# A change to a kernel

A Trainium2 kernel in raw Bass. Each change is traced through the code before it is run; then its result is given, and at the end why.

## The inputs

From the reference program:

~~~python
kernel_name = 'mk_audio_tower_d1_tok_audfeat512_r4_58e2a1'
~~~

The reference program's inputs, by name, type and shape:

~~~text
x: float32 [64, 750, 2]
L0_tok_W: float32 [256, 128]
L0_tok_b: float32 [128]
L0_tok_gamma: float32 [128]
L0_tok_beta: float32 [128]
L0_attn_W_dq: float32 [128, 64]
L0_attn_W_uq: float32 [64, 128]
L0_attn_W_qr: float32 [64, 16]
L0_attn_W_dkv: float32 [128, 85]
L0_attn_W_ukv: float32 [85, 256]
L0_attn_W_kr: float32 [128, 16]
L0_attn_W_o: float32 [128, 128]
L0_attn_q_ln_g: float32 [64]
L0_attn_q_ln_b: float32 [64]
L0_attn_kv_ln_g: float32 [85]
L0_attn_kv_ln_b: float32 [85]
L0_ffn_Wuz: float32 [256, 128]
L0_ffn_buz: float32 [256]
L0_ffn_Wwz: float32 [256, 256]
L0_ffn_bwz: float32 [256]
L0_ffn_Wur: float32 [256, 128]
L0_ffn_bur: float32 [256]
L0_ffn_Wwr: float32 [256, 256]
L0_ffn_bwr: float32 [256]
L0_ffn_Wu: float32 [256, 128]
L0_ffn_bu: float32 [256]
L0_ffn_Ww: float32 [256, 256]
L0_ffn_bw: float32 [256]
L0_ffn_Wo: float32 [128, 256]
L0_ffn_bo: float32 [128]
~~~

## The kernel

This version passes the check below. Parts that the changes do not touch are left out, as marked.

~~~python
from contextlib import ExitStack
import numpy as np
import concourse.bass as bass
from concourse import mybir
F32 = mybir.dt.float32
BF16 = mybir.dt.bfloat16
ALU = mybir.AluOpType
ACT = mybir.ActivationFunctionType
AX_X = mybir.AxisListType.X
B = 64
T = 10
NT = T // 2
D = 128
PATCH = 256
HEADS, DH, R = 8, 16, 2
HD = DH + R
DQ, DKV = D // 2, 2 * D // 3
H = 256
KC = H // 128
SCALE = float(HD) ** -0.5
LOWEST = float(np.finfo(np.float32).min)
EPS_TOK, EPS = 1e-3, 1e-5
TOKW = 0
WDOWN = TOKW + 2 * D
WKR = WDOWN + DQ + DKV
WOUT = WKR + HEADS * R
PACK_A = WOUT + D
WX = 0
WH = WX + 3 * H
WO = WH + 3 * KC * H
BIAS_X = WO + KC * D
BIAS_H = BIAS_X + 3 * KC
PACK_G = BIAS_H + 3 * KC
RG, ZG, CG = range(3)
UPQ = D + HEADS * R + 2 * HEADS * R
ROT = UPQ - D
LATENT = DQ + DKV
GROUPS = [[0], [1, 2], [3, 4]]
GROUP_STAGES = ("proj", "norm_tok", "norm_pre", "x_norm_turn", "down", "norm_down", "down_turn", "up_q")
PART = 3
def parts(j):
    S = 2 * j + 2
    n = -(-S // PART)
    return [(S * i // n, S * (i + 1) // n) for i in range(n)]
def attention(j):
    S = 2 * j + 2
    out = []
    for i, (a, b) in enumerate(parts(j)):
        out.append((("prod", j, i), 0.07 + 0.15 * (b - a), False))
        out.append((("reduce", j, i), 0.07 + 0.15 * (b - a), False))
    out.append((("softmax", j), 0.2 + 0.02 * S, False))
    out.append((("weigh", j), 0.2, True))
    for m in range(2):
        out.append((("mix", j, m), 0.07 + 0.067 * S, m == 0))
    out.append((("mix_norm", j), 0.2, False))
    out.append((("mix_turn", j), 0.0, True))
    out.append((("attn_out", j), 0.0, True))
    out.append((("stats_gru", j), 0.3, True))
    out.append((("norm_gru", j), 0.32, True))
    out.append((("gru_in_turn", j), 0.0, True))
    return out
def order():
    o = [("x_turn", 0)]
    lag = 1
    for n, s in enumerate(GROUP_STAGES):
        o.append((s, 0))
        if n == 0:
            o.append(("x_turn", 1))
        if n >= lag:
            o.append((GROUP_STAGES[n - lag], 1))
    o += [("up_kv", 0)]
    rest = [(s, 1) for s in GROUP_STAGES[len(GROUP_STAGES) - lag:]] + [("up_kv", 1), ("up_kv", 2)]
    rest += [(s, 2) for s in GROUP_STAGES]
    for stage, _, behind in attention(0):
        if behind and rest:
            o.append(rest.pop(0))
        o.append(stage)
    later = [(s, 0.3, True) for s in rest] + [(("up_kv", j), 0.0, False) for j in (3, 4)]
    later = attention(1) + later
    for j in range(2, NT):
        later += attention(j)
    later.reverse()
    def slot(budget):
        first = True
        while later and budget > 0:
            stage, cost, behind = later[-1]
            if behind and not first:
                break
            later.pop()
            o.append(stage)
            budget -= cost
            first = False
    for j in range(NT):
        while any(st == ("gru_in_turn", j) for st, _, _ in later):
            slot(1e9)
        o.append(("gru_x", j))
        for t in (2 * j, 2 * j + 1):
            o.append(("gru_reset", t))
            slot(0.8)
            o.append(("gru_update", t))
            o.append(("gru_candidate", t))
            slot(1.0)
        o.append(("out", j))
    return o
ORDER = order()
KEEP = (8, {})
def audio_tower(nc, x, pack_a, pack_q, pack_kv, rows, pack_g, rope, out):
    with ExitStack() as ctx:
        def sb(name, shape, dt=F32):
            return ctx.enter_context(nc.sbuf_tensor(name, shape, dt))
        def bank(name):
            return ctx.enter_context(nc.psum_tensor(name, [128, 512], F32))
        def sem(name):
            return ctx.enter_context(nc.semaphore(name))
# ... lines 115 to 120 left out
        row_b = sb("row_b", [1, 2 * D])
        gamma_b = sb("gamma_b", [128, 2 * D])
        cs = sb("cs", [128, NT, 2, ROT])
        ident = sb("ident", [128, 128])
        ones = sb("ones", [1, 128])
# ... lines 126 to 130 left out
        hn = sb("hn", [128, NT, D])
        hg = sb("hg", [128, NT, D])
        h1 = sb("h1", [128, NT, D])
        xn = sb("xn", [128, NT, D])
# ... lines 135 to 137 left out
        cn = sb("cn", [128, NT, LATENT])
# ... lines 139 to 145 left out
        prod = sb("prod", [128, T, HEADS, HD])
# ... lines 147 to 152 left out
        prod_v = sb("prod_v", [128, T, HEADS, DH])
# ... lines 154 to 157 left out
        xg = sb("xg", [128, NT, D])
        xgT = sb("xgT", [128, T, B])
        stats = sb("stats", [128, NT, 5, 6])
        mv = sb("mv", [128, NT, 5, 2])
        ve = sb("ve", [128, 5, NT])
        rstd = sb("rstd", [128, 5, NT])
        hs = sb("hs", [128, KC, T, B])
        tr = sb("tr", [128, KC, B])
        tz = sb("tz", [128, KC, B])
        tc = sb("tc", [128, KC, B])
# ... lines 168 to 170 left out
        ot = sb("ot", [128, NT, D])
        o = sb("o", [128, NT, D])
        turn_ps = bank("turn_ps")
        mm_ps = bank("mm_ps")
        kv_ps = bank("kv_ps")
        res_ps = bank("res_ps")
# ... lines 177 to 183 left out
        s_gamma = sem("s_gamma")
# ... lines 185 to 195 left out
        NORMS = ("tok", "pre", "down", "gru")
        s_stats = {n: sem(f"s_stats_{n}") for n in NORMS}
        s_mv = {n: sem(f"s_mv_{n}") for n in NORMS}
        s_ve = {n: sem(f"s_ve_{n}") for n in NORMS}
        s_rstd = {n: sem(f"s_rstd_{n}") for n in NORMS}
        s_hn = sem("s_hn")
        s_hg = sem("s_hg")
        s_h1 = sem("s_h1")
        s_xn = sem("s_xn")
# ... lines 205 to 207 left out
        s_down = sem("s_down")
        s_cn = sem("s_cn")
# ... lines 210 to 215 left out
        s_q_plain = sem("s_q_plain")
        s_rot_parts = sem("s_rot_parts")
        s_q_rot = sem("s_q_rot")
        s_k_rot = sem("s_k_rot")
        s_k = sem("s_k")
        s_v = sem("s_v")
        s_prod = sem("s_prod")
        s_sc = sem("s_sc")
        s_masked = sem("s_masked")
        s_mx = sem("s_mx")
        s_scm = sem("s_scm")
        s_p = sem("s_p")
        s_den = sem("s_den")
        s_rden = sem("s_rden")
        s_prod_v = sem("s_prod_v")
        s_mixed = sem("s_mixed")
# ... lines 232 to 235 left out
        s_h2h = sem("s_h2h")
        s_xg = sem("s_xg")
# ... lines 238 to 250 left out
        s_ot = sem("s_ot")
        s_o = sem("s_o")
        s_stored = sem("s_stored")
        block = ctx.enter_context(nc.Block())
        def w_x(g, m):
            return w_g[:, WX + g * H + m * 128:WX + g * H + (m + 1) * 128]
        def w_h(g, kc, m):
            at = (g * KC + kc) * H + m * 128
            return w_hs[:, at:at + 128]
        def w_o(kc):
            at = 3 * KC * H + kc * D
            return w_hs[:, at:at + D]
        def r_cols(m, t):
            return rz_ps[m][:, (t % 2) * B:(t % 2 + 1) * B]
        def z_cols(m, t):
            return rz_ps[m][:, (2 + t % 2) * B:(3 + t % 2) * B]
        def c_cols(m, t):
            return c_ps[m][:, (t % 2) * B:(t % 2 + 1) * B]
        def parts_done(j):
            return sum(len(parts(i)) for i in range(j))
        def tiles_done(g):
            return GROUPS[g][-1] + 1
        @block.sync
        def _(sp):
            sp.dma_start(x_sb[:, :], x[:, 0:(T + 1) * D]).then_inc(s_x, 16)
            sp.dma_start(gamma_b[:, :], rows[1:2, :].broadcast_to([128, 2 * D])).then_inc(s_gamma, 16)
            sp.dma_start(w_kv[:, :], pack_kv).then_inc(s_wkv, 16)
            sp.dma_start(w_g[:, :], pack_g).then_inc(s_wg, 16)
            for stage, j, *_ in ORDER:
                if stage == "out":
                    sp.wait_ge(s_o, j + 1)
                    for par in range(2):
                        sp.dma_start(out[:, 2 * j + par, :], o[par * B:(par + 1) * B, j, :]).then_inc(s_stored, 16)
            sp.wait_ge(s_stored, 16 * T)
        @block.gpsimd
        def _(pool):
            nc.gpsimd.memset(warm[:, :], 0.0).then_inc(s_warm, 1)
            nc.gpsimd.memset(ident[:, :], 0.0).then_inc(s_const, 1)
            nc.gpsimd.memset(ones[:, :], 1.0).then_inc(s_const, 1)
            nc.gpsimd.memset(minus_half[:, :], -0.5).then_inc(s_const, 1)
            pool.wait_ge(s_const, 3)
            nc.gpsimd.affine_select(out=ident[:, :], in_=ident[:, :], compare_op=ALU.not_equal, fill=1.0, base=0,
                                    pattern=[[-1, 128]], channel_multiplier=1).then_inc(s_ident, 1)
            def group_power(name, at, n, g, eps):
                a, b = GROUPS[g][0], GROUPS[g][-1] + 1
                pool.wait_ge(s_mv[name], n * b)
                nc.gpsimd.tensor_scalar(ve[:, at:at + n, a:b], mv[:, a:b, at:at + n, 1].rearrange("p j n -> p n j"),
                                        1.0, eps, ALU.mult, ALU.add).then_inc(s_ve[name], 1)
                pool.wait_ge(s_ve[name], g + 1)
                half = minus_half[:, 0:n * (b - a)].rearrange("p (n j) -> p n j", n=n)
                nc.gpsimd.tensor_tensor(rstd[:, at:at + n, a:b], ve[:, at:at + n, a:b], half,
                                        ALU.pow).then_inc(s_rstd[name], 1)
            for stage, j, *_ in ORDER:
                a, b = (GROUPS[j][0], GROUPS[j][-1] + 1) if stage in GROUP_STAGES else (j, j + 1)
                if stage == "norm_tok":
                    group_power("tok", 0, 1, j, EPS_TOK)
                if stage == "norm_pre":
                    group_power("pre", 1, 1, j, EPS)
                if stage == "norm_down":
                    group_power("down", 2, 2, j, EPS)
                    if j == 0:
                        pool.wait_ge(s_wg, 16)
                        nc.gpsimd.tensor_scalar(w_hs[:, 0:2 * KC * H], w_g[:, WH:WH + 2 * KC * H], 0.5, 1.0,
                                                ALU.mult, ALU.mult).then_inc(s_scaled, 1)
                        nc.gpsimd.tensor_scalar(w_hs[:, 2 * KC * H:3 * KC * H],
                                                w_g[:, WH + 2 * KC * H:WH + 3 * KC * H], 0.25, 1.0,
                                                ALU.mult, ALU.mult).then_inc(s_scaled, 1)
                        nc.gpsimd.tensor_scalar(w_hs[:, 3 * KC * H:], w_g[:, WO:WO + KC * D], 0.5, 1.0,
                                                ALU.mult, ALU.mult).then_inc(s_scaled, 1)
                if stage == "up_q":
                    pool.wait_ge(s_rot, j + 1)
                    if j == 0:
                        pool.wait_ge(s_rope, 16)
                    nc.gpsimd.tensor_tensor(rot_cos[:, a:b, :], rot[:, a:b, :], cs[:, a:b, 0, :], ALU.mult) \
                        .then_inc(s_rot_parts, 1)
# ... lines 326 to 329 left out
                    for r in range(R):
                        nc.gpsimd.tensor_tensor(dst[:, :, :, r], rots[:, :, :, 1 - r], sins[:, :, :, r], ALU.mult) \
                            .then_inc(s_rot_parts, 1)
                    pool.wait_ge(s_rot_parts, 3 * (j + 1))
                    qr = HEADS * R
                    for i in range(a, b):
                        cos_i, sin_i = rot_cos[:, i, :], rot_sin[:, i, :]
                        nc.gpsimd.tensor_tensor(q[:, i, :, DH:HD], cos_i[:, 0:qr].rearrange("p (h r) -> p h r", r=R),
                                                sin_i[:, 0:qr].rearrange("p (h r) -> p h r", r=R), ALU.add) \
                            .then_inc(s_q_rot, 1)
                        nc.gpsimd.tensor_tensor(k[:, 2 * i:2 * i + 2, :, DH:HD],
                                                cos_i[:, qr:].rearrange("p (s h r) -> p s h r", s=2, r=R),
                                                sin_i[:, qr:].rearrange("p (s h r) -> p s h r", s=2, r=R), ALU.add) \
                            .then_inc(s_k_rot, 1)
                if stage == "weigh":
                    pool.wait_ge(s_p, j + 1)
                    pool.wait_ge(s_v, j + 1)
                    if j:
                        pool.wait_ge(s_mixed, 2 * j)
                    S = 2 * j + 2
                    vs = v[:, 0:S, :, :].rearrange("p s h d -> p (s h) d")
                    ps = p[:, 0:S, :].rearrange("p s h -> p (s h)").unsqueeze(2)
                    nc.gpsimd.tensor_tensor(prod_v[:, 0:S, :, :].rearrange("p s h d -> p (s h) d"), vs,
                                            ps.broadcast_to([128, S * HEADS, DH]), ALU.mult).then_inc(s_prod_v, 1)
                if stage == "stats_gru":
                    pool.wait_ge(s_mv["gru"], j + 1)
                    nc.gpsimd.tensor_scalar(ve[:, 4, j:j + 1], mv[:, j, 4, 1:2], 1.0, EPS, ALU.mult, ALU.add) \
                        .then_inc(s_ve["gru"], 1)
                    pool.wait_ge(s_ve["gru"], j + 1)
                    nc.gpsimd.tensor_tensor(rstd[:, 4, j:j + 1], ve[:, 4, j:j + 1], minus_half[:, 0:1], ALU.pow) \
                        .then_inc(s_rstd["gru"], 1)
        @block.scalar
        def _(act):
            act.dma_start(w_a[:, :], pack_a).then_inc(s_wa, 16)
            act.dma_start(row_b[:, :], rows[0:1, :]).then_inc(s_rows, 16)
            act.dma_start(w_q[:, :], pack_q).then_inc(s_wq, 16)
            act.dma_start(cs[:, :, :, :], rope).then_inc(s_rope, 16)
            act.wait_ge(s_warm, 1)
            nc.scalar.activation(warm[:, :], warm[:, :], ACT.Tanh)
            for stage, j, *_ in ORDER:
                a, b = (GROUPS[j][0], GROUPS[j][-1] + 1) if stage in GROUP_STAGES else (j, j + 1)
                n = b - a
                if stage == "x_turn":
                    act.wait_ge(s_xT_ps, j + 1)
                    if j == 0:
                        nc.scalar.copy(xT[:, 0:3 * B], turn_ps[:, 0:3 * B]).then_inc(s_xT, 1)
                    else:
                        nc.scalar.copy(xT[:, 3 * B:], kv_ps[:, 0:(T - 2) * B]).then_inc(s_xT, 1)
                if stage == "x_norm_turn":
                    act.wait_ge(s_xnT_ps, j + 1)
                    nc.scalar.copy(xnT[:, a:b, :].rearrange("p j c -> p (j c)"), turn_ps[:, 0:n * D]).then_inc(s_xnT, 1)
                    nc.scalar.copy(xnT2[:, a:b, :, :].rearrange("p j s (e b) -> p (j s) e b", e=2),
                                   turn_ps[:, 0:n * D].rearrange("p (s b) -> p s b", b=B).unsqueeze(2)
                                   .broadcast_to([128, 2 * n, 2, B])).then_inc(s_xnT2, 1)
                if stage == "down_turn":
                    act.wait_ge(s_cT_ps, j + 1)
                    if j == 0:
                        act.wait_ge(s_wq, 16)
                        act.wait_ge(s_wkv, 16)
                    nc.scalar.activation(cqT[:, a:b, :].rearrange("p j c -> p (j c)"), turn_ps[0:DQ, 0:n * D],
                                         ACT.Identity, bias=w_q[:, D + HEADS * R + 1:D + HEADS * R + 2],
                                         scale=w_q[:, D + HEADS * R:D + HEADS * R + 1]).then_inc(s_cqT, 1)
                    nc.scalar.activation(ckvT[:, a:b, :, :].rearrange("p j s (e b) -> p (j s) e b", e=2),
                                         turn_ps[0:DKV, n * D:2 * n * D].rearrange("p (s b) -> p s b", b=B)
# ... lines 394 to 408 left out
                if stage == "softmax":
# ... lines 410 to 413 left out
                    S = 2 * j + 2
# ... lines 415 to 421 left out
                if stage == "gru_in_turn":
                    act.wait_ge(s_xgT_ps, j + 1)
                    nc.scalar.copy(xgT[:, 2 * j:2 * j + 2, :],
                                   turn_ps[:, 0:D].rearrange("p (s b) -> p s b", s=2)).then_inc(s_xgT, 1)
                t = j
                if stage == "gru_reset" and t:
                    for m in range(KC):
                        act.wait_ge(s_r_ps[m], t)
                        nc.scalar.activation(tr[:, m, :], r_cols(m, t), ACT.Tanh, scale=0.5,
                                             bias=half_bias[:, m:m + 1]).then_inc(s_tr[m], 1)
                if stage == "gru_update":
                    if t == 0:
                        act.wait_ge(s_hbias, 2)
                    for m in range(KC):
                        act.wait_ge(s_z_ps[m], t + 1)
                        nc.scalar.activation(tz[:, m, :], z_cols(m, t), ACT.Tanh, scale=0.5,
                                             bias=half_bias[:, KC + m:KC + m + 1]).then_inc(s_tz[m], 1)
                if stage == "gru_candidate":
                    for m in range(KC):
                        act.wait_ge(s_c_ps[m], t + 1)
                        nc.scalar.activation(tc[:, m, :], c_cols(m, t), ACT.Tanh,
                                             bias=half_bias[:, 2 * KC + m:2 * KC + m + 1]).then_inc(s_tc[m], 1)
                if stage == "out":
                    act.wait_ge(s_out_ps, j + 1)
                    nc.scalar.activation(ot[:, j, :], res_ps[:, 0:D], ACT.Tanh, scale=0.5).then_inc(s_ot, 1)
        @block.vector
        def _(dve):
            nc.vector.memset(zeros[:, :], 0.0).then_inc(s_zeros, 1)
            stats_done = {n: 0 for n in NORMS}
            def moments(name, rows_):
                for j, at, src in rows_:
                    nc.vector.bn_stats(stats[:, j, at, :], src).then_inc(s_stats[name], 1)
                for j, at, src in rows_:
                    stats_done[name] += 1
                    dve.wait_ge(s_stats[name], stats_done[name])
                    nc.vector.bn_aggr(mv[:, j, at, :], stats[:, j, at, :]).then_inc(s_mv[name], 1)
            def normed(dst, src, j, at):
                return nc.vector.tensor_scalar(dst, src, mv[:, j, at, 0:1], rstd[:, at, j:j + 1], ALU.subtract,
                                               ALU.mult)
            for stage, j, *part in ORDER:
                a, b = (GROUPS[j][0], GROUPS[j][-1] + 1) if stage in GROUP_STAGES else (j, j + 1)
                n = b - a
                if stage == "norm_tok":
                    dve.wait_ge(s_proj, j + 1)
                    moments("tok", [(a + i, 0, mm_ps[:, i * D:(i + 1) * D]) for i in range(n)])
                    dve.wait_ge(s_rstd["tok"], j + 1)
                    for i in range(n):
                        normed(hn[:, a + i, :], mm_ps[:, i * D:(i + 1) * D], a + i, 0).then_inc(s_hn, 1)
                    dve.wait_ge(s_hn, b)
                    if j == 0:
                        dve.wait_ge(s_gamma, 16)
                    gains = gamma_b[:, 0:D].unsqueeze(1).broadcast_to([128, n, D])
                    shifts = gamma_b[:, D:2 * D].unsqueeze(1).broadcast_to([128, n, D])
                    nc.vector.tensor_tensor(hg[:, a:b, :], hn[:, a:b, :], gains, ALU.mult).then_inc(s_hg, 1)
                    dve.wait_ge(s_hg, j + 1)
                    nc.vector.tensor_tensor(h1[:, a:b, :], hg[:, a:b, :], shifts, ALU.add).then_inc(s_h1, 1)
                if stage == "norm_pre":
                    dve.wait_ge(s_h1, j + 1)
                    moments("pre", [(i, 1, h1[:, i, :]) for i in range(a, b)])
                    dve.wait_ge(s_rstd["pre"], j + 1)
                    for i in range(a, b):
                        normed(xn[:, i, :], h1[:, i, :], i, 1).then_inc(s_xn, 1)
                if stage == "norm_down":
                    dve.wait_ge(s_down, j + 1)
                    at = [(a + i, s, kv_ps[:, i * LATENT + c:i * LATENT + d])
                          for i in range(n) for s, c, d in ((2, 0, DQ), (3, DQ, LATENT))]
                    moments("down", at)
                    dve.wait_ge(s_rstd["down"], j + 1)
                    for i, s, src in at:
                        dst = cn[:, i, 0:DQ] if s == 2 else cn[:, i, DQ:LATENT]
                        normed(dst, src, i, s).then_inc(s_cn, 1)
                S = 2 * j + 2
                if stage == "prod":
                    lo, hi = parts(j)[part[0]]
                    if part[0] == 0:
                        dve.wait_ge(s_q_rot, j + 1)
                        dve.wait_ge(s_q_plain, j + 1)
                        dve.wait_ge(s_k_rot, j + 1)
                        dve.wait_ge(s_k, j + 1)
                    flat = "p s h d -> p s (h d)"
                    qj = q[:, j:j + 1, :, :].rearrange(flat).broadcast_to([128, hi - lo, HEADS * HD])
                    nc.vector.tensor_tensor(prod[:, lo:hi, :, :].rearrange(flat), k[:, lo:hi, :, :].rearrange(flat),
                                            qj, ALU.mult).then_inc(s_prod, 1)
                if stage == "reduce":
                    lo, hi = parts(j)[part[0]]
                    dve.wait_ge(s_prod, parts_done(j) + part[0] + 1)
                    nc.vector.tensor_reduce(sc[:, lo:hi, :], prod[:, lo:hi, :, :], AX_X, ALU.add).then_inc(s_sc, 1)
                if stage == "softmax":
                    dve.wait_ge(s_sc, parts_done(j + 1))
                    nc.vector.memset(sc[0:B, S - 1, :], LOWEST).then_inc(s_masked, 1)
                    dve.wait_ge(s_masked, j + 1)
                    nc.vector.tensor_reduce(mx[:, :], sc[:, 0:S, :].rearrange("p s h -> p h s"), AX_X, ALU.max) \
                        .then_inc(s_mx, 1)
                    dve.wait_ge(s_mx, j + 1)
                    if j:
                        dve.wait_ge(s_p, j)
                    nc.vector.tensor_tensor(scm[:, 0:S, :], sc[:, 0:S, :],
                                            mx[:, :].unsqueeze(1).broadcast_to([128, S, HEADS]), ALU.subtract) \
                        .then_inc(s_scm, 1)
                if stage == "weigh":
                    dve.wait_ge(s_p, j + 1)
                    nc.vector.tensor_reduce(den[:, :], p[:, 0:S, :].rearrange("p s h -> p h s"), AX_X, ALU.add) \
                        .then_inc(s_den, 1)
                    dve.wait_ge(s_den, j + 1)
                    nc.vector.reciprocal(rden[:, :], den[:, :]).then_inc(s_rden, 1)
                if stage == "mix":
                    dve.wait_ge(s_prod_v, j + 1)
                    half = slice(part[0] * (D // 2), (part[0] + 1) * (D // 2))
                    nc.vector.tensor_reduce(mixed[:, half],
                                            prod_v[:, 0:S, :, :].rearrange("p s h d -> p (h d) s")[:, half, :], AX_X,
                                            ALU.add).then_inc(s_mixed, 1)
                if stage == "mix_norm":
                    dve.wait_ge(s_mixed, 2 * (j + 1))
                    dve.wait_ge(s_rden, j + 1)
                    nc.vector.tensor_tensor(on[:, j, :].rearrange("p (h d) -> p h d", h=HEADS),
# ... lines 537 to 541 left out
                    moments("gru", [(j, 4, res_ps[:, 0:D])])
                if stage == "norm_gru":
                    dve.wait_ge(s_rstd["gru"], j + 1)
                    dve.wait_ge(s_h2h, j + 1)
                    normed(xg[:, j, :], res_ps[:, 0:D], j, 4).then_inc(s_xg, 1)
                t = j
                if stage == "gru_reset":
                    if t == 0:
                        dve.wait_ge(s_wg, 16)
                        nc.vector.tensor_tensor(half_bias[:, :], w_g[:, BIAS_X:BIAS_X + 3 * KC],
                                                w_g[:, BIAS_H:BIAS_H + 3 * KC], ALU.add).then_inc(s_hbias, 1)
                        dve.wait_ge(s_hbias, 1)
                        nc.vector.tensor_scalar(half_bias[:, 0:2 * KC], half_bias[:, 0:2 * KC], 0.5, None,
                                                ALU.mult).then_inc(s_hbias, 1)
                    for m in range(KC) if t else ():
                        dve.wait_ge(s_tr[m], t)
# ... lines 558 to 586 left out
        def _(pe):
            turn_read, mm_read, kv_read, res_read = [], [], [], []
            def wait_for(read):
                for s, n in read:
                    pe.wait_ge(s, n)
            def keep_clock(n):
                for _ in range(n):
                    nc.tensor.matmul(c_ps[1][:, :], zeros[:, 0:128], zeros[:, :], start=True, stop=True)
# ... lines 595 to 598 left out
            for stage, j, *_ in ORDER:
# ... lines 600 to 723 left out
                if stage == "gru_update":
                    if t % 2 == 0:
                        both = xgT[:, t:t + 2, :].rearrange("p s b -> p (s b)")
                        for m in range(KC):
# ... lines 728 to 731 left out
                            if t == 0:
                                mm.then_inc(s_c_ps[m], 1)
                    for m in range(KC) if t else ():
                        pe.wait_ge(s_tr[m], t)
                        for kc in range(KC):
                            mm = nc.tensor.matmul(z_cols(m, t), w_h(ZG, kc, m), hs[:, kc, t - 1, :],
                                                  start=False, stop=(kc == KC - 1), skip_group_check=True)
                        mm.then_inc(s_z_ps[m], 1)
                if stage == "gru_candidate" and t:
                    for kc in range(KC):
                        pe.wait_ge(s_rh[kc], t)
                        for m in range(KC):
                            mm = nc.tensor.matmul(c_cols(m, t), w_h(CG, kc, m), rh[:, kc, :], start=False,
                                                  stop=(kc == KC - 1), skip_group_check=True)
                            if kc == KC - 1:
                                mm.then_inc(s_c_ps[m], 1)
                if stage == "out":
                    wait_for(res_read)
                    nc.tensor.matmul(res_ps[:, 0:D], ones[:, :], row_b[:, D:2 * D], start=True, stop=False)
                    for kc in range(KC):
                        pe.wait_ge(s_hs[kc], 2 * j + 2)
                        both = hs[:, kc, 2 * j:2 * j + 2, :].rearrange("p s b -> p (s b)")
                        mm = nc.tensor.matmul(res_ps[:, 0:D], both, w_o(kc), start=False, stop=(kc == KC - 1))
                    mm.then_inc(s_out_ps, 1)
                    res_read = [(s_ot, j + 1)]
def kernel(**inputs):
    import concourse.bacc as bacc
    from concourse.bass_utils import run_bass_kernel_spmd
    a = {n: np.asarray(w) for n, w in inputs.items()}
    def chunks(w):
        return w.reshape(-1, 128, w.shape[1]).transpose(1, 0, 2).reshape(128, -1)
    f, g = "L0_attn_", "L0_ffn_"
    pack_a = np.concatenate([chunks(a["L0_tok_W"]), a[f + "W_dq"], a[f + "W_dkv"], a[f + "W_kr"], a[f + "W_o"].T], 1)
    pack_q = np.concatenate([a[f + "W_uq"], a[f + "W_qr"], a[f + "q_ln_g"][:, None],
                             a[f + "q_ln_b"][:, None]], 1)
    pack_kv = np.concatenate([a[f + "W_ukv"], a[f + "kv_ln_g"][:, None], a[f + "kv_ln_b"][:, None]], 1)
    rows = np.stack([np.concatenate([a["L0_tok_b"], a[g + "bo"]]),
                     np.concatenate([a["L0_tok_gamma"], a["L0_tok_beta"]])])
    pack_g = np.concatenate([a[g + n].T for n in ("Wur", "Wuz", "Wu")] +
                            [chunks(a[g + n].T) for n in ("Wwr", "Wwz", "Ww", "Wo")] +
                            [chunks(a[g + n][:, None]) for n in ("bur", "buz", "bu", "bwr", "bwz", "bw")], 1)
    time = np.arange(T, dtype=np.float32)
    cos = np.repeat(np.cos(time)[:, None], HEADS * R, 1)
    sin = np.sin(time)[:, None] * np.tile(np.array([-1, 1], np.float32), HEADS)
    rot = np.stack([cos, sin], 1).reshape(NT, 2, 2, HEADS * R).astype(np.float32)
    query = np.repeat(rot.transpose(1, 0, 2, 3), B, 0)[:, :, :, None]
    keys = np.broadcast_to(rot.transpose(0, 2, 1, 3)[None], (128, NT, 2, 2, HEADS * R))
    rope = np.concatenate([query, keys], 3).reshape(128, NT, 2, ROT)
    arrays = {"x": a["x"].reshape(B, -1), "pack_a": pack_a, "pack_q": pack_q, "pack_kv": pack_kv, "rows": rows,
              "pack_g": pack_g, "rope": rope}
    arrays = {n: np.ascontiguousarray(w) for n, w in arrays.items()}
    nc = bacc.Bacc("TRN2", target_bir_lowering=False, num_devices=1)
    args = [nc.dram_tensor(n, w.shape, mybir.dt.from_np(w.dtype), kind="ExternalInput").ap() for n, w in arrays.items()]
    out = nc.dram_tensor("out", (B, T, D), F32, kind="ExternalOutput").ap()
    audio_tower(nc, *args, out)
    r = run_bass_kernel_spmd(nc, [arrays], core_ids=[0])
    return r.results[0]["out"]
~~~

## The check

Each version is built for the chip and then run in the instruction-level simulator with its race detector on. The run must end, and the outputs must be finite and agree with the reference within bounds. A version can fail by a data race, a semaphore race, a deadlock, NaN or inf, wrong values, a read of memory that it has not written, or a refusal by the build. The simulator fills memory that was never written with NaN and refuses most reads of bytes that still belong to an earlier tile.

## Change 1, to the kernel above

~~~diff
--- before.py
+++ after.py
@@ -36,7 +36,8 @@
 ROT = UPQ - D
 LATENT = DQ + DKV
 GROUPS = [[0], [1, 2], [3, 4]]
-GROUP_STAGES = ("proj", "norm_tok", "norm_pre", "x_norm_turn", "down", "norm_down", "down_turn", "up_q")
+GROUP_STAGES = ("proj", "stats_tok", "norm_tok", "stats_pre", "norm_pre", "x_norm_turn", "down", "stats_down",
+                "norm_down", "down_turn", "up_q")
 PART = 3
 def parts(j):
     S = 2 * j + 2
@@ -44,10 +45,13 @@
     return [(S * i // n, S * (i + 1) // n) for i in range(n)]
 def attention(j):
     S = 2 * j + 2
-    out = []
-    for i, (a, b) in enumerate(parts(j)):
-        out.append((("prod", j, i), 0.07 + 0.15 * (b - a), False))
-        out.append((("reduce", j, i), 0.07 + 0.15 * (b - a), False))
+    n = len(parts(j))
+    size = lambda i: parts(j)[i][1] - parts(j)[i][0]
+    out = [(("prod", j, 0), 0.0, False)] if n > 1 else [(("prod", j, 0), 0.4, False)]
+    for i in range(1, n):
+        out.append((("prod", j, i), 0.07 + 0.15 * size(i), False))
+        out.append((("reduce", j, i), 0.07 + 0.15 * size(i), False))
+    out.append((("reduce", j, 0), 0.07 + 0.15 * size(0), False))
     out.append((("softmax", j), 0.2 + 0.02 * S, False))
     out.append((("weigh", j), 0.2, True))
     for m in range(2):
@@ -56,39 +60,42 @@
     out.append((("mix_turn", j), 0.0, True))
     out.append((("attn_out", j), 0.0, True))
     out.append((("stats_gru", j), 0.3, True))
-    out.append((("norm_gru", j), 0.32, True))
+    out.append((("norm_gru", j), 0.1, True))
     out.append((("gru_in_turn", j), 0.0, True))
     return out
 def order():
-    o = [("x_turn", 0)]
-    lag = 1
-    for n, s in enumerate(GROUP_STAGES):
-        o.append((s, 0))
-        if n == 0:
-            o.append(("x_turn", 1))
-        if n >= lag:
-            o.append((GROUP_STAGES[n - lag], 1))
-    o += [("up_kv", 0)]
-    rest = [(s, 1) for s in GROUP_STAGES[len(GROUP_STAGES) - lag:]] + [("up_kv", 1), ("up_kv", 2)]
-    rest += [(s, 2) for s in GROUP_STAGES]
-    for stage, _, behind in attention(0):
-        if behind and rest:
-            o.append(rest.pop(0))
+    o = [("x_turn", 0), ("proj", 0), ("x_turn", 1), ("stats_tok", 0), ("proj", 1), ("norm_tok", 0),
+         ("stats_pre", 0), ("stats_tok", 1), ("norm_pre", 0), ("x_norm_turn", 0), ("norm_tok", 1), ("down", 0),
+         ("stats_down", 0), ("stats_pre", 1), ("norm_down", 0), ("down_turn", 0), ("norm_pre", 1), ("up_q", 0),
+         ("up_kv", 0), ("x_norm_turn", 1), ("down", 1)]
+    gaps = {("reduce", 0, 0): [("stats_down", 1)], ("softmax", 0): [("norm_down", 1)],
+            ("mix_norm", 0): [("down_turn", 1)], ("attn_out", 0): [("up_q", 1)],
+            ("norm_gru", 0): [("up_kv", 1)], ("gru_in_turn", 0): [("up_kv", 2)]}
+    for stage, _, _ in attention(0):
         o.append(stage)
-    later = [(s, 0.3, True) for s in rest] + [(("up_kv", j), 0.0, False) for j in (3, 4)]
-    later = attention(1) + later
-    for j in range(2, NT):
+        o += gaps.get(stage, [])
+    cost = {"stats_tok": 0.5, "norm_tok": 0.1, "stats_pre": 0.5, "norm_pre": 0.1, "stats_down": 0.9,
+            "norm_down": 0.2}
+    third = [((s, 2), cost.get(s, 0.0), True) for s in GROUP_STAGES] + [(("up_kv", j), 0.0, True) for j in (3, 4)]
+    second = attention(1) + attention(2)
+    later = []
+    while second or third:
+        later += second[:2]
+        second = second[2:]
+        if third:
+            later.append(third.pop(0)[:2] + (False,))
+    for j in range(3, NT):
         later += attention(j)
     later.reverse()
     def slot(budget):
         first = True
         while later and budget > 0:
-            stage, cost, behind = later[-1]
+            stage, took, behind = later[-1]
             if behind and not first:
                 break
             later.pop()
             o.append(stage)
-            budget -= cost
+            budget -= took
             first = False
     for j in range(NT):
         while any(st == ("gru_in_turn", j) for st, _, _ in later):
@@ -96,12 +103,14 @@
         o.append(("gru_x", j))
         for t in (2 * j, 2 * j + 1):
             o.append(("gru_reset", t))
-            slot(0.8)
+            slot(SLOTS[0])
             o.append(("gru_update", t))
+            slot(SLOTS[1])
             o.append(("gru_candidate", t))
-            slot(1.0)
+            slot(SLOTS[2])
         o.append(("out", j))
     return o
+SLOTS = (0.5, 0.5, 1.0)
 ORDER = order()
 KEEP = (8, {})
 def audio_tower(nc, x, pack_a, pack_q, pack_kv, rows, pack_g, rope, out):
@@ -161,6 +170,7 @@
         mv = sb("mv", [128, NT, 5, 2])
         ve = sb("ve", [128, 5, NT])
         rstd = sb("rstd", [128, 5, NT])
+        shift = sb("shift", [128, 5, NT])
         hs = sb("hs", [128, KC, T, B])
         tr = sb("tr", [128, KC, B])
         tz = sb("tz", [128, KC, B])
@@ -198,6 +208,7 @@
         s_mv = {n: sem(f"s_mv_{n}") for n in NORMS}
         s_ve = {n: sem(f"s_ve_{n}") for n in NORMS}
         s_rstd = {n: sem(f"s_rstd_{n}") for n in NORMS}
+        s_shift = {n: sem(f"s_shift_{n}") for n in NORMS}
         s_hn = sem("s_hn")
         s_hg = sem("s_hg")
         s_h1 = sem("s_h1")
@@ -220,6 +231,7 @@
         s_k = sem("s_k")
         s_v = sem("s_v")
         s_prod = sem("s_prod")
+        s_prod_pool = sem("s_prod_pool")
         s_sc = sem("s_sc")
         s_masked = sem("s_masked")
         s_mx = sem("s_mx")
@@ -270,6 +282,35 @@
             return sum(len(parts(i)) for i in range(j))
         def tiles_done(g):
             return GROUPS[g][-1] + 1
+        def affine_tok(eng, nc_eng, g):
+            a, b = GROUPS[g][0], tiles_done(g)
+            gains = gamma_b[:, 0:D].unsqueeze(1).broadcast_to([128, b - a, D])
+            shifts = gamma_b[:, D:2 * D].unsqueeze(1).broadcast_to([128, b - a, D])
+            eng.wait_ge(s_hn, b)
+            eng.wait_ge(s_gamma, 16)
+            nc_eng.tensor_tensor(hg[:, a:b, :], hn[:, a:b, :], gains, ALU.mult).then_inc(s_hg, 1)
+            eng.wait_ge(s_hg, g + 1)
+            nc_eng.tensor_tensor(h1[:, a:b, :], hg[:, a:b, :], shifts, ALU.add).then_inc(s_h1, 1)
+        def query_key_products(eng, nc_eng, j, i):
+            lo, hi = parts(j)[i]
+            eng.wait_ge(s_q_rot, j + 1)
+            eng.wait_ge(s_q_plain, j + 1)
+            eng.wait_ge(s_k_rot, j + 1)
+            eng.wait_ge(s_k, j + 1)
+            flat = "p s h d -> p s (h d)"
+            queries = q[:, j:j + 1, :, :].rearrange(flat).broadcast_to([128, hi - lo, HEADS * HD])
+            return nc_eng.tensor_tensor(prod[:, lo:hi, :, :].rearrange(flat), k[:, lo:hi, :, :].rearrange(flat),
+                                        queries, ALU.mult)
+        def weighted_values(eng, nc_eng, j):
+            S = 2 * j + 2
+            eng.wait_ge(s_p, j + 1)
+            eng.wait_ge(s_v, j + 1)
+            if j:
+                eng.wait_ge(s_mixed, 2 * j)
+            weights = p[:, 0:S, :].rearrange("p s h -> p (s h)").unsqueeze(2).broadcast_to([128, S * HEADS, DH])
+            nc_eng.tensor_tensor(prod_v[:, 0:S, :, :].rearrange("p s h d -> p (s h) d"),
+                                 v[:, 0:S, :, :].rearrange("p s h d -> p (s h) d"), weights, ALU.mult) \
+                .then_inc(s_prod_v, 1)
         @block.sync
         def _(sp):
             sp.dma_start(x_sb[:, :], x[:, 0:(T + 1) * D]).then_inc(s_x, 16)
@@ -300,14 +341,17 @@
                 half = minus_half[:, 0:n * (b - a)].rearrange("p (n j) -> p n j", n=n)
                 nc.gpsimd.tensor_tensor(rstd[:, at:at + n, a:b], ve[:, at:at + n, a:b], half,
                                         ALU.pow).then_inc(s_rstd[name], 1)
-            for stage, j, *_ in ORDER:
+            for stage, j, *part in ORDER:
                 a, b = (GROUPS[j][0], GROUPS[j][-1] + 1) if stage in GROUP_STAGES else (j, j + 1)
-                if stage == "norm_tok":
+                if stage == "stats_tok":
                     group_power("tok", 0, 1, j, EPS_TOK)
-                if stage == "norm_pre":
+                if stage == "stats_pre":
                     group_power("pre", 1, 1, j, EPS)
-                if stage == "norm_down":
+                if stage == "stats_down":
                     group_power("down", 2, 2, j, EPS)
+                if stage == "norm_tok" and j == len(GROUPS) - 1:
+                    affine_tok(pool, nc.gpsimd, j)
+                if stage == "up_q":
                     if j == 0:
                         pool.wait_ge(s_wg, 16)
                         nc.gpsimd.tensor_scalar(w_hs[:, 0:2 * KC * H], w_g[:, WH:WH + 2 * KC * H], 0.5, 1.0,
@@ -317,7 +361,6 @@
                                                 ALU.mult, ALU.mult).then_inc(s_scaled, 1)
                         nc.gpsimd.tensor_scalar(w_hs[:, 3 * KC * H:], w_g[:, WO:WO + KC * D], 0.5, 1.0,
                                                 ALU.mult, ALU.mult).then_inc(s_scaled, 1)
-                if stage == "up_q":
                     pool.wait_ge(s_rot, j + 1)
                     if j == 0:
                         pool.wait_ge(s_rope, 16)
@@ -341,16 +384,11 @@
                                                 cos_i[:, qr:].rearrange("p (s h r) -> p s h r", s=2, r=R),
                                                 sin_i[:, qr:].rearrange("p (s h r) -> p s h r", s=2, r=R), ALU.add) \
                             .then_inc(s_k_rot, 1)
-                if stage == "weigh":
-                    pool.wait_ge(s_p, j + 1)
-                    pool.wait_ge(s_v, j + 1)
-                    if j:
-                        pool.wait_ge(s_mixed, 2 * j)
-                    S = 2 * j + 2
-                    vs = v[:, 0:S, :, :].rearrange("p s h d -> p (s h) d")
-                    ps = p[:, 0:S, :].rearrange("p s h -> p (s h)").unsqueeze(2)
-                    nc.gpsimd.tensor_tensor(prod_v[:, 0:S, :, :].rearrange("p s h d -> p (s h) d"), vs,
-                                            ps.broadcast_to([128, S * HEADS, DH]), ALU.mult).then_inc(s_prod_v, 1)
+                if stage == "prod" and len(parts(j)) > 1 and part[0] == 0:
+                    pool.wait_ge(s_sc, parts_done(j))
+                    query_key_products(pool, nc.gpsimd, j, 0).then_inc(s_prod_pool, 1)
+                if stage == "weigh" and j:
+                    weighted_values(pool, nc.gpsimd, j)
                 if stage == "stats_gru":
                     pool.wait_ge(s_mv["gru"], j + 1)
                     nc.gpsimd.tensor_scalar(ve[:, 4, j:j + 1], mv[:, j, 4, 1:2], 1.0, EPS, ALU.mult, ALU.add) \
@@ -366,9 +404,29 @@
             act.dma_start(cs[:, :, :, :], rope).then_inc(s_rope, 16)
             act.wait_ge(s_warm, 1)
             nc.scalar.activation(warm[:, :], warm[:, :], ACT.Tanh)
+            def shifted(dst, src, j, at):
+                return nc.scalar.activation(dst, src, ACT.Identity, bias=shift[:, at, j:j + 1],
+                                            scale=rstd[:, at, j:j + 1])
             for stage, j, *_ in ORDER:
                 a, b = (GROUPS[j][0], GROUPS[j][-1] + 1) if stage in GROUP_STAGES else (j, j + 1)
                 n = b - a
+                if stage == "norm_tok" and j:
+                    act.wait_ge(s_shift["tok"], j)
+                    for i in range(n):
+                        shifted(hn[:, a + i, :], mm_ps[:, i * D:(i + 1) * D], a + i, 0).then_inc(s_hn, 1)
+                if stage == "norm_pre" and j:
+                    act.wait_ge(s_shift["pre"], j)
+                    for i in range(a, b):
+                        shifted(xn[:, i, :], h1[:, i, :], i, 1).then_inc(s_xn, 1)
+                if stage == "norm_down" and j:
+                    act.wait_ge(s_shift["down"], j)
+                    for i in range(n):
+                        for s, c, d in ((2, 0, DQ), (3, DQ, LATENT)):
+                            shifted(cn[:, a + i, c:d], kv_ps[:, i * LATENT + c:i * LATENT + d], a + i, s) \
+                                .then_inc(s_cn, 1)
+                if stage == "norm_gru" and j:
+                    act.wait_ge(s_shift["gru"], j)
+                    shifted(xg[:, j, :], res_ps[:, 0:D], j, 4).then_inc(s_xg, 1)
                 if stage == "x_turn":
                     act.wait_ge(s_xT_ps, j + 1)
                     if j == 0:
@@ -458,53 +516,51 @@
             def normed(dst, src, j, at):
                 return nc.vector.tensor_scalar(dst, src, mv[:, j, at, 0:1], rstd[:, at, j:j + 1], ALU.subtract,
                                                ALU.mult)
+            def shifts(name, a, b, at, n):
+                if a:
+                    nc.vector.scalar_tensor_tensor(out=shift[:, at:at + n, a:b],
+                                                   in0=mv[:, a:b, at:at + n, 0].rearrange("p j n -> p n j"),
+                                                   scalar=-1.0, in1=rstd[:, at:at + n, a:b], op0=ALU.mult,
+                                                   op1=ALU.mult).then_inc(s_shift[name], 1)
             for stage, j, *part in ORDER:
                 a, b = (GROUPS[j][0], GROUPS[j][-1] + 1) if stage in GROUP_STAGES else (j, j + 1)
                 n = b - a
-                if stage == "norm_tok":
+                if stage == "stats_tok":
                     dve.wait_ge(s_proj, j + 1)
                     moments("tok", [(a + i, 0, mm_ps[:, i * D:(i + 1) * D]) for i in range(n)])
+                if stage == "norm_tok":
                     dve.wait_ge(s_rstd["tok"], j + 1)
-                    for i in range(n):
-                        normed(hn[:, a + i, :], mm_ps[:, i * D:(i + 1) * D], a + i, 0).then_inc(s_hn, 1)
-                    dve.wait_ge(s_hn, b)
-                    if j == 0:
-                        dve.wait_ge(s_gamma, 16)
-                    gains = gamma_b[:, 0:D].unsqueeze(1).broadcast_to([128, n, D])
-                    shifts = gamma_b[:, D:2 * D].unsqueeze(1).broadcast_to([128, n, D])
-                    nc.vector.tensor_tensor(hg[:, a:b, :], hn[:, a:b, :], gains, ALU.mult).then_inc(s_hg, 1)
-                    dve.wait_ge(s_hg, j + 1)
-                    nc.vector.tensor_tensor(h1[:, a:b, :], hg[:, a:b, :], shifts, ALU.add).then_inc(s_h1, 1)
-                if stage == "norm_pre":
+                    if j == 0:
+                        normed(hn[:, 0, :], mm_ps[:, 0:D], 0, 0).then_inc(s_hn, 1)
+                    shifts("tok", a, b, 0, 1)
+                    if j < len(GROUPS) - 1:
+                        affine_tok(dve, nc.vector, j)
+                if stage == "stats_pre":
                     dve.wait_ge(s_h1, j + 1)
                     moments("pre", [(i, 1, h1[:, i, :]) for i in range(a, b)])
+                if stage == "norm_pre":
                     dve.wait_ge(s_rstd["pre"], j + 1)
-                    for i in range(a, b):
-                        normed(xn[:, i, :], h1[:, i, :], i, 1).then_inc(s_xn, 1)
+                    if j == 0:
+                        normed(xn[:, 0, :], h1[:, 0, :], 0, 1).then_inc(s_xn, 1)
+                    shifts("pre", a, b, 1, 1)
+                if stage == "stats_down":
+                    dve.wait_ge(s_down, j + 1)
+                    moments("down", [(a + i, s, kv_ps[:, i * LATENT + c:i * LATENT + d])
+                                     for i in range(n) for s, c, d in ((2, 0, DQ), (3, DQ, LATENT))])
                 if stage == "norm_down":
-                    dve.wait_ge(s_down, j + 1)
-                    at = [(a + i, s, kv_ps[:, i * LATENT + c:i * LATENT + d])
-                          for i in range(n) for s, c, d in ((2, 0, DQ), (3, DQ, LATENT))]
-                    moments("down", at)
                     dve.wait_ge(s_rstd["down"], j + 1)
-                    for i, s, src in at:
-                        dst = cn[:, i, 0:DQ] if s == 2 else cn[:, i, DQ:LATENT]
-                        normed(dst, src, i, s).then_inc(s_cn, 1)
+                    for s, c, d in ((2, 0, DQ), (3, DQ, LATENT)) if j == 0 else ():
+                        normed(cn[:, 0, c:d], kv_ps[:, c:d], 0, s).then_inc(s_cn, 1)
+                    shifts("down", a, b, 2, 2)
                 S = 2 * j + 2
-                if stage == "prod":
-                    lo, hi = parts(j)[part[0]]
-                    if part[0] == 0:
-                        dve.wait_ge(s_q_rot, j + 1)
-                        dve.wait_ge(s_q_plain, j + 1)
-                        dve.wait_ge(s_k_rot, j + 1)
-                        dve.wait_ge(s_k, j + 1)
-                    flat = "p s h d -> p s (h d)"
-                    qj = q[:, j:j + 1, :, :].rearrange(flat).broadcast_to([128, hi - lo, HEADS * HD])
-                    nc.vector.tensor_tensor(prod[:, lo:hi, :, :].rearrange(flat), k[:, lo:hi, :, :].rearrange(flat),
-                                            qj, ALU.mult).then_inc(s_prod, 1)
+                if stage == "prod" and (len(parts(j)) == 1 or part[0]):
+                    query_key_products(dve, nc.vector, j, part[0]).then_inc(s_prod, 1)
                 if stage == "reduce":
                     lo, hi = parts(j)[part[0]]
-                    dve.wait_ge(s_prod, parts_done(j) + part[0] + 1)
+                    if len(parts(j)) > 1 and part[0] == 0:
+                        dve.wait_ge(s_prod_pool, j)
+                    else:
+                        dve.wait_ge(s_prod, max(parts_done(j) - j, 0) + max(part[0], 1) + (j > 0))
                     nc.vector.tensor_reduce(sc[:, lo:hi, :], prod[:, lo:hi, :, :], AX_X, ALU.add).then_inc(s_sc, 1)
                 if stage == "softmax":
                     dve.wait_ge(s_sc, parts_done(j + 1))
@@ -519,6 +575,8 @@
                                             mx[:, :].unsqueeze(1).broadcast_to([128, S, HEADS]), ALU.subtract) \
                         .then_inc(s_scm, 1)
                 if stage == "weigh":
+                    if j == 0:
+                        weighted_values(dve, nc.vector, j)
                     dve.wait_ge(s_p, j + 1)
                     nc.vector.tensor_reduce(den[:, :], p[:, 0:S, :].rearrange("p s h -> p h s"), AX_X, ALU.add) \
                         .then_inc(s_den, 1)
@@ -542,8 +600,10 @@
                     moments("gru", [(j, 4, res_ps[:, 0:D])])
                 if stage == "norm_gru":
                     dve.wait_ge(s_rstd["gru"], j + 1)
-                    dve.wait_ge(s_h2h, j + 1)
-                    normed(xg[:, j, :], res_ps[:, 0:D], j, 4).then_inc(s_xg, 1)
+                    if j == 0:
+                        dve.wait_ge(s_h2h, j + 1)
+                        normed(xg[:, j, :], res_ps[:, 0:D], j, 4).then_inc(s_xg, 1)
+                    shifts("gru", a, b, 4, 1)
                 t = j
                 if stage == "gru_reset":
                     if t == 0:
~~~

### Trace

1. Hunks in order.
- `GROUP_STAGES` gains `stats_tok`, `stats_pre`, `stats_down`.
- `attention` issues `("reduce", j, 0)` last and changes costs.
- `order()` is rebuilt with `gaps`, `third`, `second` and three `SLOTS` per step.
- `shift`, `s_shift` and `s_prod_pool` are added.
- Helpers `affine_tok`, `query_key_products`, `weighted_values` are shared between engines.
- Pool takes the group 2 affine and part 0 of the products for j>=1. DVE takes `weighted_values` for j=0. The `w_hs` scaling moves to `up_q`.
- ACT takes the normalisations for j>=1 (`hn`, `xn`, `cn`, `xg`), reading `mm_ps`, `kv_ps`, `res_ps`.
- DVE splits statistics from norms, writes `shift`, and has new `s_prod` waits.

2. Does the `s_prod` count match? Parts per j are 1, 2, 2, 3, 4, so `parts_done` is 0, 1, 3, 5, 8. DVE increments 1, 1, 1, 2, 3 times, cumulatively 1, 2, 3, 5, 8. The wait gives j=0: 0+1+0=1. j=1 part 1: 0+1+1=2. j=2: 1+1+1=3. j=3: 4, 5. j=4: 6, 7, 8. Every value matches. `s_prod_pool` gets one increment for each j>=1, and `dve.wait_ge(s_prod_pool, j)` agrees.

3. Can Pool overwrite `prod` while an old reduce reads it? `pool.wait_ge(s_sc, parts_done(j))` covers all earlier reduces. DVE's own parts follow `softmax` j-1, which waits for `parts_done(j)` in total. No overlap is left: for j=1 Pool has rows 0:2 and DVE 2:4.

4. `prod_v`: DVE writes it for j=0 after `s_p` and `s_v`, and `mix` waits for `s_prod_v` 1. Pool's j=1 write waits for `s_mixed` 2. Both orders are held by semaphores.

5. `shift`: DVE writes it after waiting for `s_rstd[name]`, which follows `s_mv`, and ACT waits for `s_shift[name]` >= j. Group 1 gives 1 and group 2 gives 2; the gru norm gives j. `hn` group 2: ACT increments bring `s_hn` to 5, and Pool waits for b=5. `scalar_tensor_tensor` has both inputs in SBUF from partition 0, so the quadrant rule in the Trainium skill's page "VectorE: DVE Perf Modes" is met. The ACT scale and bias are [128,1] SBUF operands, which "ScalarE: Activation LUTs" allows.

6. Static order. Every engine walks `ORDER`, so a stage pair sharing one PSUM bank must not be interleaved with a stage that overwrites the bank and that the engine of the last read first waits for. Among the users of `res_ps` are the gru input (`moments("gru", [(j, 4, res_ps[:, 0:D])])` and then `shifted(xg[:, j, :], res_ps[:, 0:D], j, 4)`) and `out` (`nc.tensor.matmul(res_ps[:, 0:D], ones..., start=True)`). Can `out` fall between `stats_gru` and `norm_gru`? The slots have to be run by hand.

7. The `later` list. Attention 1 and 2 have 14 entries each, and one of `third` follows each pair. For attention 2 the tail is: prod, prod, stats_down; reduce, reduce, norm_down; softmax, weigh, down_turn; mix0, mix1, up_q; mix_norm, mix_turn, up_kv 3; attn_out, stats_gru, up_kv 4; norm_gru, gru_in_turn. The entries from `third` are marked False. weigh, mix0, mix_turn, attn_out, stats_gru, norm_gru and gru_in_turn are True, so they stop a slot unless first.

8. j=0. t=0: slot 0.5 takes prod, prod (0.37), proj 2, reduce; slot 0.5 takes reduce, stats_tok 2; slot 1.0 takes softmax and stops at weigh. t=1: weigh, norm_tok 2; then mix0 (0.338), mix1; then stats_pre 2, mix_norm, stopping at mix_turn. Then `out` 0. No gru input of tile 1 is open here, since attn_out 1 is still in `later`.

9. j=1. The `slot(1e9)` loop drains until gru_in_turn 1 has gone. Its last call starts with gru_in_turn 1 and runs on through down 2, prod, prod, stats_down, the reduces, norm_down and softmax 2, stopping at weigh 2. t=2: slot 0.5 takes weigh (0.2) and down_turn and stops at mix0. Slot 0.5 takes mix0 (0.07+0.067*6=0.472, leaving 0.028) and mix1. Slot 1.0 takes up_q and mix_norm and stops at mix_turn.

10. t=3: slot 0.5 takes mix_turn and up_kv 3 and stops at attn_out. Slot 0.5 takes attn_out 2 and stops at stats_gru. Slot 1.0 takes stats_gru 2 (0.3) and up_kv 4, and `if behind and not first: break` stops at norm_gru 2. Then `o.append(("out", j))` appends `out` 1. The order is attn_out 2, stats_gru 2, up_kv 4, out 1, norm_gru 2. The suspicion of step 6 is confirmed.

11. What happens at `out` 1? PE runs `wait_for(res_read)` before its first matmul. The assignment of `res_read` in `attn_out` is left out; by its name and use it lists the readers of the bank, the last of them being the `xg` write that increments `s_xg`, to 3 for tile 2. ACT increments `s_xg` for tile 2 only in `norm_gru` 2, after `act.wait_ge(s_out_ps, j + 1)` = 2 of stage `out` 1. PE increments `s_out_ps` to 2 only after its `wait_for`. ACT waits for PE and PE waits for ACT: a cycle independent of timing.

12. If the unseen list did not name `s_xg`, PE would overwrite `res_ps` with `start=True` while tile 2's value is still unread by `norm_gru`. That would be a wrong `xg` or a race, so no reading of the hidden line rescues this order.

13. Did the earlier order split the pair? With slots 0.8 and 1.0, tile 2's attention tail is drained whole at j=2, and for tiles 3 and 4 the slots end at mix_turn before `out`. The pair was never split, so the hidden wait was harmless there.

14. Remaining place: the dropped `dve.wait_ge(s_h2h, j + 1)` for j>=1. The increment of `s_h2h` is left out, so nothing is concluded from it.

15. Weighing. Counts, operands and new buffers close. The order built by `SLOTS` puts `out` 1 between the write of `res_ps` for tile 2 and its last read. The forecast is a hang on PE and ACT at `out` 1, certain on every schedule if the bank wait is on `s_xg`; a race on `res_ps` is the lesser alternative.

Verdict before the run: it deadlocks (chance of passing: 4 in 100).

### Result

The version deadlocked.

~~~text
DeadlockException: Deadlock detected!
simulate(): machine quiescent with 10 timeline(s) still parked — deadlock:
  Core 0: ACT waits for PE, PE waits for ACT.
  Core 0: ACT is stuck at I-369 (Activation, kernel.py:504): s_out_ps (Sem196) is 1 and must be >= 2. PE I-1197 (Matmult, kernel.py:814) would add 1, but comes 3 instructions after I-1192, where PE is stuck; 3 more instructions would add to it.
  Core 0: PE is stuck at I-1192 (EventSemaphore, just before kernel.py:810): s_xg (Sem174) is 2 and must be >= 3. ACT I-371 (Activation, kernel.py:408) would add 1, but comes 1 instruction after I-369, where ACT is stuck; 2 more instructions would add to it.
  Core 0: DVE is stuck at I-741 (TensorScalarPtr, kernel.py:644): s_ot (Sem197) is 1 and must be >= 2. ACT I-369 (Activation, kernel.py:504) would add 1, but ACT is stuck at it; 3 more instructions would add to it.
  Core 0: PL is stuck at I-193 (EventSemaphore, just before kernel.py:311): s_p (Sem164) is 3 and must be >= 4. ACT I-377 (Activation, kernel.py:473) would add 1, but comes 4 instructions after I-369, where ACT is stuck; 1 more instruction would add to it.
  Core 0: SP is stuck at I-60 (DMACopy, kernel.py:324): s_o (Sem198) is 1 and must be 
~~~

## Trying a fix

Steps 10 and 11 found it: PE lacks `s_xg` 3, ACT lacks `s_out_ps` 2. By the same rule `norm_gru` 3 and 4 fall behind `out` 2 and 3. Each must come before that `out`; the `True` flag splits every pair, so `attention` is the place to mend.

~~~diff
--- before.py
+++ after.py
@@ -61,5 +61,5 @@
     out.append((("attn_out", j), 0.0, True))
     out.append((("stats_gru", j), 0.3, True))
-    out.append((("norm_gru", j), 0.1, True))
+    out.append((("norm_gru", j), 0.1, False))
     out.append((("gru_in_turn", j), 0.0, True))
     return out
~~~

At t=3, 5 and 7 the last slot has 1.0: `stats_gru` takes 0.3, `norm_gru` 0.1, and the slot stops at `gru_in_turn`. So `norm_gru` 2, 3 and 4 precede `out` 1, 2 and 3; the rest of the order is unchanged. No count changes. The risk is a fault that the hang hid, such as the dropped `s_h2h` wait or a left-out line on the later tiles. It weighs little, since tile 1 ran the same path. Chance of passing: 88 in 100.

The patched version passed the check.

The run bears out the cause: `norm_gru` ahead of `out` lets the check pass, though the patched version was not run on a chip. "splits every pair" is false: no `out` comes between `stats_gru` and `norm_gru` of tiles 0 and 1. "must" is too strong: `attn_out`, `stats_gru` and `norm_gru` of a tile all after that `out` would also serve, as tiles 2, 3 and 4 had it before the change. The patch cures the cycle. Draining up to `norm_gru` before `o.append(("out", j))` should break it too, but was not run.

## Why change 1 failed

The rule comes from the code and the message: one stream per engine, in `ORDER`, so two waits on two engines cannot end when the increment that each needs stands behind the other wait. Before the change the slots and the drain loop let no `out` fall between a tile's write of `res_ps` and its last read. A chip would hang too: the Trainium skill's page "Debugging Trainium Hangs" names an unsatisfiable set of semaphore waits as a hang, and ACT's queue is strict FIFO.

The trace in hindsight. The forecast was right. Steps 9 to 11 decided it. In step 7 "one of `third` follows each pair" fails for the last of the 14 pairs, since `third` has 13 entries; the list in that step is right, and the order does not change. Step 11 rested on the left-out assignment of `res_read`; the message settles it by printing `s_xg` (Sem174) is 2 and must be >= 3, which removes the alternative of step 12. The trace stopped at `out` 1 and did not follow the same slots on to tiles 3 and 4. The dropped wait on `s_h2h` in step 14 was not what hung; the patched version leaves it dropped and passes.

To carry over. When a change reorders stages on engines that all walk one list, expand the list by hand to its end and look, for each shared buffer such as a PSUM bank, for a stage that overwrites a value between its write and its last read. Where there is one, check that the engine of the last read does not first wait for that stage.
